# A change to a kernel

A Trainium2 kernel in raw Bass. Each change is traced through the code before it is run; then its result is given, and at the end why.

## The inputs

From the reference program:

~~~python
kernel_name = 'mk_macaron_d1_jaxref_r8_cd50b3'
~~~

The reference program's inputs, by name, type and shape:

~~~text
L0_attn_x: float32 [8, 512, 128]
L0_attn_time_mix_k: float32 [1, 1, 128]
L0_attn_time_mix_v: float32 [1, 1, 128]
L0_attn_time_mix_r: float32 [1, 1, 128]
L0_attn_time_decay: float32 [128]
L0_attn_time_first: float32 [128]
L0_attn_Wk: float32 [128, 128]
L0_attn_Wv: float32 [128, 128]
L0_attn_Wr: float32 [128, 128]
L0_attn_Wo: float32 [128, 128]
L0_ffn_gate_w: float32 [128, 8]
L0_ffn_w1: float32 [8, 128, 512]
L0_ffn_w3: float32 [8, 128, 512]
L0_ffn_w2: float32 [8, 512, 128]
~~~

## The kernel

This version passes the check below. Parts that the changes do not touch are left out, as marked.

~~~python
from collections import Counter, namedtuple
from contextlib import ExitStack
import concourse.bass as bass
from concourse import mybir
ALU = mybir.AluOpType
ACT = mybir.ActivationFunctionType
AX = mybir.AxisListType
F32 = mybir.dt.float32
F16 = mybir.dt.float16
BF16 = mybir.dt.bfloat16
I32 = mybir.dt.int32
U8 = mybir.dt.uint8
P = 128
B, S, D = 8, 512, 128
E, F, TOPK = 8, 512, 2
FC = F // P
JU = S // P
FIRST = (2, 2, 2, 2)
SECOND = (3, 3, 2)
UNITS = FIRST + SECOND
R1 = len(FIRST)
RUNS = len(UNITS)
SET = tuple(r % R1 for r in range(RUNS))
SETS = max(SET) + 1
U0 = tuple(sum(UNITS[r // R1 * R1:r]) for r in range(RUNS))
UG = max(UNITS)
JG = UG * JU
T = 128
STEPS = tuple((u * S * TOPK + E * (T - 1)) // T for u in UNITS)
SINGLES = E + 1
PAIRS = tuple((n - SINGLES) // 2 for n in STEPS)
NQ = tuple(n + SINGLES for n in PAIRS)
ROWS = tuple(max(STEPS[g::R1]) * T for g in range(SETS))
START = tuple(sum(STEPS[:r]) for r in range(RUNS + 1))
QSTART = tuple(sum(NQ[:r]) for r in range(RUNS + 1))
TILES = START[RUNS]
assert all(n == 2 * p + SINGLES for n, p in zip(STEPS, PAIRS)) and len(SECOND) <= R1
UPW, DNW = 4 * F // 2, FC * D
WORDS = UPW + DNW
EPS = 1e-5
WS = 64.0
MAGIC = 0x5F3759DF
NEG = -1e30
BIG = 3e38
STEEP = 60.0
XSLOTS = 3
SLOTS = 3
YSLOTS = 4
RING = 6
SKEW = 3
NORM = ("stats", "rsqrt", "norm", "hi", "lo", "turn", "xnT", "logits", "keep")
MIX = ("combine", "mstats", "mrsqrt", "mnorm", "hi_m", "lo_m", "turn_m", "xT", "pk", "k", "pv", "v", "peak", "pr", "r",
       "gaps", "exps", "sum_a", "sum_b", "weigh", "divide", "divide2", "att", "out", "add")
CHOOSE = ("pick", "pick2", "count", "place", "place2", "scatter", "tiles", "weights")
FINISH = ("combine", "write")
MIX_DONE = MIX.index("att") + 1
NEEDS = {"turn": ("norm",), "pv": ("xT",), "pr": ("xT",), "peak": ("k",), "gaps": ("peak",), "sum_a": ("exps", "v"),
         "sum_b": ("exps",), "divide": ("weigh", "r"), "scatter": ("place2",), "tiles": ("place2",),
         "weights": ("pick2",)}
HOLDS = [("turn", "A", "xnT"), ("turn_m", "A", "xT"), ("pv", "A", "v"), ("out", "A", "add"), ("count", "A", "place2"),
         ("logits", "B", "keep"), ("pk", "B", "k"), ("pr", "B", "r"), ("count", "B", "place"),
         ("xnT", "xnT", "keep"), ("pick", "routing", "weights"), ("peak", "gaps", "exps"), ("exps", "exps", "weigh"),
         ("sum_a", "sums", "att")]
WORK = {"dve": {"combine": 2.6, "stats": 1.3, "mstats": 1.3, "rsqrt": 2.2, "mrsqrt": 2.2, "lo": 0.7, "lo_m": 0.7,
                "peak": 2.0, "gaps": 1.4, "sum_a": 1.9, "sum_b": 1.9, "weigh": 1.4, "divide": 1.6, "divide2": 1.8,
                "att": 1.6, "add": 0.7, "pick": 1.7, "pick2": 1.8, "place": 2.3, "place2": 2.0, "tiles": 0.9,
                "weights": 0.2},
        "act": {"norm": 1.7, "mnorm": 1.7, "hi": 0.6, "hi_m": 0.6, "xnT": 0.6, "keep": 0.2, "xT": 1.0, "k": 0.6,
                "v": 0.6, "r": 0.6, "exps": 4.3},
        "pe": {"turn": 0.45, "logits": 0.9, "turn_m": 0.85, "pk": 1.3, "pv": 1.3, "pr": 1.3, "count": 0.9, "out": 0.9},
        "sp": {"write": 0.0, "scatter": 0.0}}
ENGINE = {step: eng for eng in WORK for step in WORK[eng]}
UP, TURN, DOWN, COPY_T, COPY_Y, SILU, H = 0.67, 0.055, 0.92, 0.3, 0.28, 0.6, 0.69
HOP, LAND, SEND, LOAD = 0.1, 2.6, 1.1, 2.3
SLIP = {"dve": 7.0, "act": 4.1, "pe": 1.4}
SPACE = 1.5
EARLY = -1
LEAD = 2
def tile_of(t):
    run = max(r for r in range(RUNS) if START[r] <= t)
    i = t - START[run]
    if i < 2 * PAIRS[run]:
        return QSTART[run] + i // 2, i % 2, 2
    return QSTART[run] + i - PAIRS[run], 0, 1
TILE_OF = [tile_of(t) for t in range(TILES)]
FIRST_STEP = [next(t for t in range(TILES) if TILE_OF[t][0] == q) for q in range(QSTART[RUNS])]
def last_step(q):
    return FIRST_STEP[q] + TILE_OF[FIRST_STEP[q]][2] - 1
class Chain:
    def __init__(self, steps, run, unit, due, start, follows=()):
        self.steps, self.run, self.unit, self.due, self.start = steps, run, unit, due, start
        self.follows, self.ends = list(follows), {}
    def next(self):
        return self.steps[len(self.ends)] if len(self.ends) < len(self.steps) else None
    def end(self):
        return self.ends.get(self.steps[-1])
class Clock:
    def __init__(self):
        self.free = dict.fromkeys(("pe", "act", "dve", "sp", "pool"), 0.0)
        self.h, self.y, self.rT, self.turned = {}, {}, {}, {}
        self.rows = {0: 0.0}
        self.turn(0, 0.0)
    def turn(self, q, at):
        run, n = max(r for r in range(RUNS) if QSTART[r] <= q), TILE_OF[FIRST_STEP[q]][2]
        at = max(at, self.rows[run], self.rT.get(q - 1, 0.0))
        at += 2 * n * TURN
        self.free["act"] = self.rT[q] = max(self.free["act"], at + HOP) + n * COPY_T
        return at
    def tile(self, t):
        q, half, _ = TILE_OF[t]
        up1 = max(self.free["pe"], self.rT[q] + HOP, self.h.get(t - 2, 0.0) + HOP) + UP
        turned = self.turn(q + 1, up1) if t + 1 < TILES and TILE_OF[t + 1][1] == 0 else up1
        up3 = turned + UP
        silu = max(self.free["act"], up1 + HOP) + SILU
        self.h[t] = self.free["dve"] = max(self.free["dve"], silu + HOP, up3 + HOP) + H
        self.free["act"], self.free["pe"] = silu, up3
        if t >= SKEW:
            down = max(up3, self.y.get(t - SKEW - 1, 0.0) + HOP) + DOWN
            self.y[t - SKEW] = max(silu, down + HOP) + COPY_Y
            self.free["act"], self.free["pe"] = self.y[t - SKEW], down
def make_plan():
    chains, mixed, gathered = [], {}, {}
    def chain(*args):
        chains.append(Chain(*args))
        return chains[-1]
    def route(run, normed):
        chain(CHOOSE, run, 0, (START[run], 0), 0.0, normed)
    never = 1e9
    route(1, [])
    for run in range(2, R1):
        route(run, [chain(NORM, run, b, (START[run], 1), 0.0) for b in range(UNITS[run])])
    for g in range(R1):
        for b in range(UNITS[g]):
            u = U0[g] + b
            need = next(r for r in range(R1, RUNS) if U0[r] <= u < U0[r] + UNITS[r])
            mixed[u] = gathered[g, b] = chain(MIX, g, b, (START[need], 2 + u), never)
        for run in range(R1, RUNS):
            if U0[run] + UNITS[run] in range(U0[g] + 1, U0[g] + UNITS[g] + 1):
                route(run, [chain(NORM, run, b, (START[run], 1), 0.0, [mixed[U0[run] + b]])
                            for b in range(UNITS[run])])
    for run in range(R1, RUNS - 1):
        for b in range(UNITS[run]):
            gathered[run, b] = chain(FINISH, run, b, (START[min(run + 2, RUNS - 1)], 3), never)
    plan, first, one = [], range(UNITS[0]), range(UNITS[1])
    def soon(run, *steps):
        plan.extend((EARLY, step, run, b) for step, b in steps)
    soon(0, *(("stats", b) for b in first), ("rsqrt", 0), ("split", 0))
    soon(0, *((step, b) for b in first for step in ("norm", "turn")[:2 - min(b, 1)]))
    soon(0, ("xnT", 0), ("hi", 0), ("lo", 0), ("split", 1))
    for b in first:
        soon(0, *((step, b + 1) for step in ("turn", "hi", "lo") if b + 1 in first), ("logits", b), ("keep", b))
        soon(0, *((step, b + 1) for step in ("xnT",) if b + 1 in first))
    soon(0, ("split", 2), *((step, 0) for step in CHOOSE))
    soon(1, *(("stats", b) for b in one), ("rsqrt", 0))
    soon(0, ("split", 3), ("split", 4))
    soon(1, *((step, b) for b in one for step in ("norm", "turn", "xnT", "hi", "lo", "logits", "keep")))
    soon(0, *(("split", e) for e in range(5, E)))
    clock, transfers, waiting = Clock(), [], []
    free, held, freed = clock.free, {}, {}
    normed = []
    left = {run: UNITS[run] * JU * TOPK for run in range(1, RUNS)}
    def ready(c):
        step, ends = c.next(), c.ends
        lane = [other for other in chains[:chains.index(c)] if other.steps is c.steps]
        if step is None or c.start == never or any(len(other.ends) <= len(ends) for other in lane):
            return None
        times = [c.start] + [ends[need] for need in NEEDS.get(step, c.steps[max(len(ends) - 1, 0):len(ends)])
                             if need in ends]
        if not ends:
            times += [other.end() for other in c.follows]
        if step == "xT":
            times += [other.ends.get("att") for other in lane[:-1]]
        if step == "keep":
            times += [other.ends.get("pick2") for other in chains if other.steps is CHOOSE and other.run < c.run]
        if step in ("norm", "mnorm") and len(normed) >= XSLOTS:
            old = normed[-XSLOTS]
            times.append(old.ends.get("lo_m" if old.steps is MIX else "turn"))
        takes = [what for first, what, _ in HOLDS if first == step]
        frees = [what for _, what, last in HOLDS if last == step]
        times += [freed.get(what, 0.0) if what in frees or held.get(what) is None else None for what in takes]
        if any(t is None for t in times):
            return None
        return max(times) + HOP
    def put(c, tile, at):
        step = c.next()
        eng = ENGINE[step]
        free[eng] = c.ends[step] = max(free[eng], at) + WORK[eng][step]
        plan.append((tile, step, c.run, c.unit))
        if step in ("norm", "mnorm"):
# ... lines 190 to 198 left out
    def ask(at, due, name, run, units):
        waiting.append([due, at, name, run, [(b, j, c) for b in units for j in range(JU) for c in range(TOPK)]])
    def send(tile, until):
        while True:
            now = [w for w in waiting if w[1] <= until and not (w[2] == "gather" and any(
                c.next() == "combine" for c in chains if c.unit == w[4][0][0] and gathered.get((c.run, c.unit)) is c
                and c.run < w[3]))]
            at = max([free["pool"]] + [min((w[1] for w in now), default=until)])
            if not now or at >= until:
                return
            due, asked, name, run, many = first = min(now)
            free["pool"] = max(free["pool"], asked) + SPACE
            transfers.append((tile, name, run, *many.pop(0)))
            if name == "scatter":
                left[run] -= 1
                if not left[run]:
                    clock.rows[run] = free["pool"] + LAND + LOAD
            if not many:
                waiting.remove(first)
                if name == "gather":
                    gathered[run, transfers[-1][3]].start = free["pool"] + LAND
    def choose(limits):
        best = None
        for c in chains:
# ... lines 223 to 226 left out
            eng = ENGINE[step]
            start = max(free[eng], at)
            if limits and eng in limits and start + WORK[eng][step] > limits[eng] and not (
                    start <= free[eng] + 0.05 and free[eng] <= limits[eng] - SLIP[eng] + 0.6):
                continue
            late = start - (free[eng] if limits else 0.0)
            key = (late > 0.15 if limits else start - min(c.due[0] > tile + LEAD, 1) * -1.0, c.due, chains.index(c))
            if best is None or key < best[0]:
                best = key, c, at
        return best and best[1:]
    for tile in range(TILES):
        clock.tile(tile)
        for run in range(RUNS - 1):
            if tile == START[run + 1] + SKEW:
                for b in range(UNITS[run]):
                    ask(free["pe"] + LAND, tile + (8 if run < R1 else 60) + b, "gather", run, [b])
                    plan.append((tile, "gather", run, b))
        send(tile, free["pe"])
        begun = free["pe"]
        limits = {"dve": begun + SLIP["dve"], "act": begun + SLIP["act"], "pe": begun + SLIP["pe"]}
        found = choose(limits)
        while found:
            put(found[0], tile, found[1])
            found = choose(limits)
        while any(tile >= START[run] - LEAD and left[run] for run in left) or (
                tile == TILES - 1 and any(c.next() for c in chains)):
            found, sent = choose(None), len(transfers)
            if found:
                put(found[0], tile, found[1])
            send(tile, 1e8)
            assert found or len(transfers) > sent
    last = [(TILES, step, RUNS - 1, b) for step in ("gather", "combine", "write") for b in range(UNITS[-1])]
    return plan + last, transfers, clock
PLAN, TRANSFERS, _ = make_plan()
def count(steps, upto):
    order = [p[1:] for p in PLAN if p[1] in steps]
    return order.index(upto) + 1
def run_of(t):
    return max(r for r in range(RUNS) if START[r] <= t)
def wait(eng, sem, value):
    if not isinstance(value, int) or value > 0:
        eng.wait_ge(sem, value)
def in_order(tile, step, before_tiles=None):
    for _, name, run, b in (p for p in PLAN if p[0] == EARLY):
        step(name, run, b)
    if before_tiles:
        before_tiles()
    for t in range(TILES):
        tile(t)
        for _, name, run, b in (p for p in PLAN if p[0] == t):
            step(name, run, b)
def last_steps(step):
    for _, name, run, b in (p for p in PLAN if p[0] == TILES):
        step(name, run, b)
def macaron_kernel(nc, x, channel_vecs, att_w, gate, w1, w3, w2, out):
    with ExitStack() as ctx:
        def sb(name, shape, dt=F32):
            return ctx.enter_context(nc.sbuf_tensor(name, shape, dt))
        def ps(name, shape, dt=F32):
            return ctx.enter_context(nc.psum_tensor(name, shape, dt))
        def sem(name):
            return ctx.enter_context(nc.semaphore(name))
        rows_in = [nc.dram_tensor(f"rows_in{g}", (ROWS[g], 2 * D), F16, kind="Internal").ap() for g in range(SETS)]
        rows_out = [nc.dram_tensor(f"rows_out{g}", (ROWS[g], D), F32, kind="Internal").ap() for g in range(SETS)]
# ... lines 291 to 306 left out
        e_desc = sb("e_desc", [P, JG, E])
        t_iota = sb("t_iota", [P, max(PAIRS + (SINGLES,)), E])
        stats = sb("stats", [P, JU, 6])
        mv = sb("mv", [P, B, JU, 2])
# ... lines 311 to 324 left out
        chosen = sb("chosen", [P, JG, E], BF16)
        one_s = sb("one_s", [P, E])
        nei = sb("nei", [P, 3, E], I32)
        kp = sb("kp", [P, 2, E])
        pc = sb("pc", [P, 1 + E])
        sc = sb("sc", [P, 1 + E])
        ne = sb("ne", [P, 5, E])
        tcmp = sb("tcmp", [P, max(NQ), E])
        teid = sb("teid", [P, max(NQ)])
        slotf = sb("slotf", [P, TOPK, JG])
        slot = sb("slot", [P, 2, B * JU], I32)
        wts = sb("wts", [P, 2, B * JU])
        ed = sb("ed", [P, 2, JG])
        eid = sb("eid", [P, QSTART[RUNS]], I32)
        rin = sb("rin", [P, SLOTS, 2, 2 * D], F16)
        rT = sb("rT", [P, 2, 2, 2 * T], F16)
        sil = sb("sil", [P, 2, FC * T])
        h = sb("h", [P, RING, FC * T])
        yrow = sb("yrow", [P, YSLOTS, D])
        yg = sb("yg", [P, UG, TOPK, JU, D])
        xT = sb("xT", [P, 2, 2, S + 2], F16)
        kk = sb("kk", [P, 2, S])
        vv = sb("vv", [P, 2, S])
        tr = sb("tr", [P, 2, S])
        stage_w = shared[:].rearrange("p (a k f) -> p a k f", a=2, k=E)
        used = [0]
        def part(cols):
            used[0] += cols
            return shared[:, used[0] - cols:used[0]]
        pp, aa, bb = (part(S + 1) for _ in range(3))
        dd, mn, e1, kv, num, den, tm, att = (part(S) for _ in range(8))
        mxx, e2 = (part(2 * S).rearrange("p (a s) -> p a s", a=2) for _ in range(2))
        pa = [ps(f"pa{q}", [P, FC * T]) for q in range(2)]
        pb = [ps(f"pb{q}", [P, FC * T]) for q in range(2)]
        pT = ps("pT", [P, 2, 2 * T], F16)
        py = ps("py", [P, D])
        bkA = ps("bkA", [P, S])
        bkB = ps("bkB", [P, S])
        s_x = [sem(f"x_in{g}") for g in range(R1)]
        s_gate = sem("gate_in")
        s_vecs = sem("vecs_in")
        s_attw = sem("att_w_in")
        s_stage = [sem(f"stage_in{i}") for i in range(E)]
        s_w2 = sem("w2_in")
        s_zrow = sem("zrow_made")
        s_fill = [sem(f"rows_zeroed{g}") for g in range(SETS)]
        s_rest = [sem(f"more_rows_zeroed{g}") for g in range(SETS)]
        s_const = sem("const_made")
        s_uphi = sem("up_hi_made")
        s_uplo = sem("up_lo_made")
        s_qf = sem("qkv_folded")
        s_qhi = sem("qkv_hi_made")
        s_qlo = sem("qkv_lo_made")
        s_wexp = sem("decay_exp_made")
        s_chain = sem("dve_chain")
        s_rstd = sem("rstd_made")
        s_xn = sem("xn_made")
        s_hi = sem("parts_hi_made")
        s_lo = sem("parts_lo_made")
        s_afull = sem("bankA_full")
        s_aread = sem("bankA_read")
        s_bfull = sem("bankB_full")
        s_bread = sem("bankB_read")
        s_chosen = sem("chosen_made")
        s_ed = sem("gap_exp_made")
        s_slots = sem("slots_made")
        s_eid = sem("tile_experts_made")
        s_scat = [sem(f"scattered{g}") for g in range(SETS)]
        s_rin = [sem(f"tile_in{i}") for i in range(SLOTS)]
        s_turn = sem("tile_turned")
        s_rT = sem("tile_copied")
# ... lines 396 to 399 left out
        s_y = sem("down_done")
        s_yrow = sem("y_copied")
        s_yst = [sem(f"y_stored{i}") for i in range(YSLOTS)]
        s_gat = [sem(f"gathered{b}") for b in range(UG)]
        s_comb = sem("combined")
# ... lines 405 to 411 left out
        A_STEPS = ("turn", "turn_m", "pv", "out", "count")
        B_STEPS = ("logits", "pk", "pr", "count")
        NORMS = ("norm", "mnorm")
        RSQRTS = ("rsqrt", "mrsqrt")
        SPLITS = {"norm": "hi", "mnorm": "hi_m"}
        def units(run, b):
            u = U0[run] + b
            return u, slice(u * JU, (u + 1) * JU)
        def xn_slot(name, run, b):
            return (count(NORMS, (name, run, b)) - 1) % XSLOTS
        xv = x.rearrange("b (j p) d -> p (b j) d", p=P)
        def load_x(queue, g):
            js = slice(U0[g] * JU, (U0[g] + UNITS[g]) * JU)
            queue.dma_start(xres[:, js, :], xv[:, js, :]).then_inc(s_x[g], 16)
        def fill(queue, g, start, end, filled):
            rows = rows_in[g][start:end, :].rearrange("(r p) c -> p r c", p=P)
            queue.dma_start(rows, zrow[:, None, :].to_broadcast([P, (end - start) // P, 2 * D])).then_inc(filled[g], 16)
        @block.sync
        def _(sp):
            ov = out.rearrange("b (j p) d -> p (b j) d", p=P)
            def stage(e):
                for n, a in enumerate((w1, w3)):
                    sp.dma_start(stage_w[:, n, e, :], a[e, :, :]).then_inc(s_stage[e], 16)
            load_x(sp, 0)
            sp.dma_start(gate_w[:], gate).then_inc(s_gate, 16)
            sp.dma_start(vecs[:], channel_vecs).then_inc(s_vecs, 16)
            stage(0)
            stage(1)
            load_x(sp, 1)
            for e in range(2, E):
                stage(e)
            sp.wait_ge(s_zrow, 1)
            fill(sp, 0, 0, STEPS[0] * T, s_fill)
            sp.dma_start(att_raw[:], att_w).then_inc(s_attw, 16)
            for e in range(E):
                sp.dma_start(ffn_w[:, e, UPW:WORDS].rearrange("p (c d) -> p c d", d=D),
                             w2[e, :, :].rearrange("(c p) d -> p c d", p=P)).then_inc(s_w2, 16)
            def load(q):
                t = FIRST_STEP[q]
                run, n = run_of(t), TILE_OF[t][2]
                if t == START[run]:
                    sp.wait_ge(s_scat[SET[run]], 16 * TOPK * JU * sum(UNITS[SET[run]:run + 1:R1]))
                wait(sp, s_turn, q - SLOTS + 1)
                at = (t - START[run]) * T
                sp.dma_start(rin[:, q % SLOTS, 0:n, :],
                             rows_in[SET[run]][at:at + n * T, :].rearrange("(n p) c -> p n c", p=P)
                             ).then_inc(s_rin[q % SLOTS], 16)
            def store(t):
                run = run_of(t)
                at = (t - START[run]) * T
                sp.wait_ge(s_yrow, t + 1)
                sp.dma_start(rows_out[SET[run]][at:at + T, :], yrow[:, t % YSLOTS, :]
                             ).then_inc(s_yst[t % YSLOTS], 16)
            def step(name, run, b):
                if name == "write":
                    u, js = units(run, b)
                    sp.wait_ge(s_comb, count(("combine",), ("combine", run, b)))
                    sp.dma_start(ov[:, js, :], xres[:, js, :]).then_inc(s_out, 16)
            for q in range(SLOTS):
                load(q)
            for t in range(TILES + SKEW + 1):
                if t < TILES and TILE_OF[t][1] == 0 and TILE_OF[t][0] + SLOTS < QSTART[RUNS]:
                    load(TILE_OF[t][0] + SLOTS)
                if t > SKEW:
                    store(t - SKEW - 1)
                for _, name, run, b in (p for p in PLAN if p[0] == t < TILES):
                    step(name, run, b)
            last_steps(step)
            sp.wait_ge(s_out, 16 * B)
        @block.gpsimd
        def _(pool):
            pool.memset(ident[:], 0.0).then_inc(s_const, 1)
            pool.memset(upper[:], 0.0).then_inc(s_const, 1)
            pool.wait_ge(s_const, 2)
            pool.affine_select(out=ident[:], in_=ident[:], compare_op=ALU.not_equal, fill=1.0, base=0,
                               pattern=[[-1, P]], channel_multiplier=1).then_inc(s_const, 1)
            pool.affine_select(out=upper[:], in_=upper[:], compare_op=ALU.is_ge, fill=1.0, base=0,
                               pattern=[[-1, P]], channel_multiplier=1).then_inc(s_const, 1)
            pool.wait_ge(s_const, 4)
            pool.tensor_copy(ident16[:], ident[:]).then_inc(s_const, 1)
            pool.iota(e_desc[:], [[0, JG], [-1, E]], E, 0, allow_small_or_imprecise_dtypes=True).then_inc(s_const, 1)
            pool.iota(t_iota[:], [[1, max(PAIRS + (SINGLES,))], [0, E]], 0, 0, allow_small_or_imprecise_dtypes=True).then_inc(s_const, 1)
            def scatter(run, b, j, c):
                g = SET[run]
                at = (U0[run] + b) * JU + j
                if (b, j, c) == (0, 0, 0):
                    pool.wait_ge(s_slots, run + 1)
                    pool.wait_ge(s_lo, max(count(("lo", "lo_m"), ("lo", run, i)) for i in range(UNITS[run])))
                    pool.wait_ge(s_fill[g], 16)
                    if run >= R1 and ROWS[g] > STEPS[g] * T:
                        pool.wait_ge(s_rest[g], 16)
                pool.indirect_dma_start(
                    rows_in[g][:], bass.IndirectOffsetOnAxis(ap=slot[:, c, at:at + 1], axis=0),
                    parts[:, at, :], None).then_inc(s_scat[g], 16)
            def gather(run, b, j, c):
                at = (U0[run] + b) * JU + j
                if (b, j, c) == (0, 0, 0):
                    for k in range(YSLOTS):
                        pool.wait_ge(s_yst[k], 16 * len(range(k, START[run + 1], YSLOTS)))
                if (j, c) == (0, 0):
                    before = [p[1:] for p in PLAN if p[1] == "gather" and p[3] == b]
                    at_b = before.index(("gather", run, b))
                    if at_b:
                        pool.wait_ge(s_comb, count(("combine",), ("combine", before[at_b - 1][1], b)))
                pool.indirect_dma_start(
                    yg[:, b, c, j, :], None, rows_out[SET[run]][0:STEPS[run] * T, :],
                    bass.IndirectOffsetOnAxis(ap=slot[:, c, at:at + 1], axis=0)).then_inc(s_gat[b], 16)
            def every(run, units):
                return [(run, b, j, c) for b in units for j in range(JU) for c in range(TOPK)]
            for one in every(0, range(UNITS[0])):
                scatter(*one)
            for gate, name, *one in TRANSFERS:
                wait(pool, s_h, gate)
                if name == "scatter":
                    scatter(*one)
                else:
                    gather(*one)
            for one in every(RUNS - 1, range(UNITS[-1])):
                gather(*one)
        @block.scalar
        def _(act):
            act.wait_ge(s_vecs, 16)
            act.activation(wdec[:, 0:1], vecs[:, 3:4], ACT.Exp).then_inc(s_wexp, 1)
            def split(e):
                act.wait_ge(s_stage[e], 32)
                act.activation(up_w[:, e, 0::2, :], stage_w[:, :, e, :], ACT.Copy, scale=WS).then_inc(s_uphi, 1)
            def split_mix():
                act.wait_ge(s_qf, 1)
                act.activation(qkv_w[:, :, 0, :], qkv_f[:], ACT.Copy, scale=WS).then_inc(s_qhi, 1)
            def copy_T(q):
                n = TILE_OF[FIRST_STEP[q]][2] * T
                act.wait_ge(s_turn, q + 1)
                if q >= 2:
                    act.wait_ge(s_up3, last_step(q - 2) + 1)
                act.activation(rT[:, q % 2, :, 0:n], pT[:, :, 0:n], ACT.Copy).then_inc(s_rT, 1)
            def copy_y(t):
                act.wait_ge(s_y, t + 1)
                wait(act, s_yst[t % YSLOTS], 16 * (t // YSLOTS))
                act.activation(yrow[:, t % YSLOTS, :], py[:], ACT.Copy).then_inc(s_yrow, 1)
            def tile(t):
                if t + 1 < TILES and TILE_OF[t + 1][1] == 0:
                    copy_T(TILE_OF[t + 1][0])
                act.wait_ge(s_up1, t + 1)
                act.activation(sil[:, t % 2, :], pa[t % 2][:], ACT.Silu, scale=1.0 / WS).then_inc(s_sil, 1)
                if t >= SKEW:
                    copy_y(t - SKEW)
            def normalise(name, run, b):
                u, js = units(run, b)
                i, at = count(NORMS, (name, run, b)), xn_slot(name, run, b)
                scale = "mrsqrt" if name == "mnorm" else "rsqrt"
                act.wait_ge(s_rstd, count(RSQRTS, (scale, run, 0 if (scale, run < 2) == ("rsqrt", True) else b)))
                if i > XSLOTS:
                    order = [p[1:] for p in PLAN if p[1] in NORMS]
                    old, orun, ob = order[i - XSLOTS - 1]
                    act.wait_ge(s_lo, count(("lo", "lo_m"), ("lo" if old == "norm" else "lo_m", orun, ob)))
                    if old == "norm":
                        act.wait_ge(s_afull, count(A_STEPS, ("turn", orun, ob)))
                for j in range(JU):
                    ins = act.activation(xn[:, at, j, :], xres[:, js, :][:, j, :], ACT.Identity,
                                         bias=shift[:, u, j:j + 1], scale=rstd[:, u, j:j + 1])
                ins.then_inc(s_xn, 1)
            def step(name, run, b):
                u, js = units(run, b)
                me = (name, run, b)
                if name == "split":
                    split(b)
                if name in NORMS:
                    normalise(name, run, b)
                if name in ("hi", "hi_m"):
                    src = ("norm" if name == "hi" else "mnorm", run, b)
                    act.wait_ge(s_xn, count(NORMS, src))
                    act.activation(parts[:, js, 0:D], xn[:, xn_slot(*src), :, :], ACT.Copy).then_inc(s_hi, 1)
                if name == "xnT":
                    act.wait_ge(s_afull, count(A_STEPS, ("turn", run, b)))
                    wait(act, s_bfull, count(("xnT",), me) and last_logits(run, b))
                    act.activation(xnT[:], bkA[:], ACT.Copy).then_inc(s_aread, 1)
                if name == "keep":
                    act.wait_ge(s_bfull, count(B_STEPS, ("logits", run, b)))
                    wait(act, s_chosen, run)
                    act.activation(logit[:, b * JU:(b + 1) * JU, :],
                                   bkB[:, 0:JU * E].rearrange("p (j e) -> p j e", e=E), ACT.Copy).then_inc(s_bread, 1)
                if name == "count":
                    act.wait_ge(s_chosen, run + 1)
                    jg = JU * UNITS[run]
                    act.activation(ed[:, 0, 0:jg], ed[:, 1, 0:jg], ACT.Tanh, scale=0.5).then_inc(s_ed, 1)
                if name == "xT":
                    act.wait_ge(s_afull, count(A_STEPS, ("turn_m", run, b)))
                    act.activation(xT[:, u % 2, :, 2:S + 2], bkA[:].bitcast(F16).rearrange("p (h s) -> p h s", h=2),
                                   ACT.Copy).then_inc(s_aread, 1)
                if name == "k":
                    act.wait_ge(s_bfull, count(B_STEPS, ("pk", run, b)))
                    wait(act, s_att, count(("att",), ("att", run, b)) - 2)
                    act.activation(kk[:, u % 2, :], bkB[:], ACT.Copy, scale=1.0 / WS).then_inc(s_bread, 1)
                if name == "v":
                    act.wait_ge(s_afull, count(A_STEPS, ("pv", run, b)))
                    act.activation(vv[:, u % 2, :], bkA[:], ACT.Copy, scale=0.5 / WS).then_inc(s_aread, 1)
                if name == "r":
                    act.wait_ge(s_bfull, count(B_STEPS, ("pr", run, b)))
                    act.activation(tr[:, u % 2, :], bkB[:], ACT.Tanh, scale=0.5 / WS).then_inc(s_bread, 1)
                if name == "exps":
                    act.wait_ge(s_min, count(("gaps",), ("gaps", run, b)))
                    wait(act, s_sums, count(("weigh",), ("weigh", run, b)) - 1)
                    act.activation(e1, mn, ACT.Exp)
                    act.activation(e2[:], mxx[:], ACT.Exp, scale=-1.0).then_inc(s_exp, 1)
            def last_logits(run, b):
                i = count(("logits",), ("logits", run, b))
                order = [p[1:] for p in PLAN if p[1] == "logits"]
                return count(B_STEPS, order[i - 2]) if i >= 2 else 0
            def before_tiles():
                act.wait_ge(s_zrow, 1)
                for g in range(2, R1):
                    load_x(act, g)
                for g in range(1, R1):
                    fill(act, g, 0, STEPS[g] * T, s_fill)
                for g in range(SETS):
                    if ROWS[g] > STEPS[g] * T:
                        fill(act, g, STEPS[g] * T, ROWS[g], s_rest)
                copy_T(0)
                split_mix()
            in_order(tile, step, before_tiles=before_tiles)
            for t in range(TILES - SKEW, TILES):
                copy_y(t)
        @block.vector
        def _(dve):
            chained = [0]
            def link(ins):
                chained[0] += 1
                ins.then_inc(s_chain, 1)
                dve.wait_ge(s_chain, chained[0])
            dve.memset(zrow[:], 0.0).then_inc(s_zrow, 1)
            dve.memset(ones16[:], 1.0)
            dve.memset(one_s[:], 1.0)
            dve.memset(pc[:, 0:1], 0.0)
            dve.memset(sc[:, 0:1], 0.0)
            dve.memset(wfull[:], 0.0)
            dve.memset(eid[:], 0)
            link(dve.memset(xT[:, :, :, 0:2], 0.0))
            def statistics(run, b):
                u, js = units(run, b)
                for j in range(JU):
                    ins = dve.bn_stats(stats[:, j, :], xres[:, js, :][:, j, :])
                link(ins)
                for j in range(JU):
                    ins = dve.bn_aggr(mv[:, u, j, :], stats[:, j, :])
                link(ins)
            def rsqrt(bs):
                v, r, w = var[:, bs, :], rstd[:, bs, :], nwt[:, bs, :]
                third = 8.0 / 3.0
                link(dve.tensor_scalar(v, mv[:, bs, :, 1], EPS, third * third, ALU.add, ALU.mult))
                link(dve.tensor_scalar(bits[:, bs, :], v.bitcast(I32), 1, None, ALU.logical_shift_right))
                link(dve.tensor_scalar(r.bitcast(I32), bits[:, bs, :], -1.0, float(MAGIC), ALU.mult, ALU.add))
                link(dve.tensor_tensor(w, r, r, ALU.mult))
                link(dve.tensor_tensor(w, w, v, ALU.mult))
                link(dve.scalar_tensor_tensor(w, w, -10.0 / 3.0, w, ALU.add, ALU.mult))
                link(dve.scalar_tensor_tensor(r, w, 5.0, r, ALU.add, ALU.mult))
                link(dve.tensor_tensor(w, r, r, ALU.mult))
# ... lines 668 to 671 left out
            def parts_lo(name, run, b):
                u, js = units(run, b)
                src = ("norm" if name == "lo" else "mnorm", run, b)
                dve.wait_ge(s_xn, count(NORMS, src))
                dve.wait_ge(s_hi, count(("hi", "hi_m"), (SPLITS[src[0]], run, b)))
                dve.tensor_tensor(parts[:, js, D:2 * D], xn[:, xn_slot(*src), :, :], parts[:, js, 0:D],
                                  ALU.subtract).then_inc(s_lo, 1)
            def pick_expert(run, c):
                jg = JU * UNITS[run]
                lg, masked, first, picked = logit[:, 0:jg, :], rt[0][:, 0:jg, :], rt[1][:, 0:jg, :], picks[:, c, 0:jg, :]
                def per_token(v):
                    return v[:, 0:jg, None].to_broadcast([P, jg, E])
                if c == 0:
                    dve.wait_ge(s_const, 7)
                    dve.wait_ge(s_bread, max(count(B_STEPS, ("logits", run, b)) for b in range(UNITS[run])))
                src = masked if c else lg
                link(dve.tensor_reduce(mx[c][:, 0:jg], src, AX.X, ALU.max))
                link(dve.tensor_tensor(first, src, per_token(mx[c]), ALU.is_equal))
                link(dve.tensor_tensor(first, first, e_desc[:, 0:jg, :], ALU.mult))
                link(dve.tensor_reduce(kx[:, 0:jg], first, AX.X, ALU.max))
                link(dve.tensor_tensor(picked, e_desc[:, 0:jg, :], per_token(kx), ALU.is_equal))
                if c == 0:
                    link(dve.scalar_tensor_tensor(masked, picked, -BIG, lg, ALU.mult, ALU.add))
                else:
                    wait(dve, s_ed, run)
                    dve.tensor_tensor(ed[:, 1, 0:jg], mx[1][:, 0:jg], mx[0][:, 0:jg], ALU.subtract)
                    dve.tensor_tensor(chosen[:, 0:jg, :], picks[:, 0, 0:jg, :], picks[:, 1, 0:jg, :],
# ... lines 699 to 719 left out
                def each(i):
                    return ne[:, i, None, :].to_broadcast([P, jg, E])
# ... lines 722 to 732 left out
            def tiles(run):
                np, nq = PAIRS[run], NQ[run]
                dve.tensor_tensor(tcmp[:, 0:np, :], t_iota[:, 0:np, :], pc[:, None, 1:].to_broadcast([P, np, E]),
                                  ALU.is_ge)
                link(dve.tensor_tensor(tcmp[:, np:nq, :], t_iota[:, 0:SINGLES, :],
                                       sc[:, None, 1:].to_broadcast([P, SINGLES, E]), ALU.is_ge))
                te = teid[:, 0:nq]
                link(dve.tensor_reduce(te, tcmp[:, 0:nq, :], AX.X, ALU.add))
                dve.tensor_scalar(eid[:, QSTART[run]:QSTART[run + 1]], te, float(E - 1), float(WORDS), ALU.min,
                                  ALU.mult).then_inc(s_eid, 1)
            def expert_weights(run):
                jg = JU * UNITS[run]
                js = slice(U0[run] * JU, U0[run] * JU + jg)
                dve.wait_ge(s_ed, run + 1)
                half = 0.25 / WS
                dve.tensor_scalar(wts[:, 0, js], ed[:, 0, 0:jg], -half, half, ALU.mult, ALU.add)
                dve.tensor_scalar(wts[:, 1, js], ed[:, 0, 0:jg], half, half, ALU.mult, ALU.add)
            def split(e):
                dve.wait_ge(s_uphi, e + 1)
                dve.scalar_tensor_tensor(up_w[:, e, 1::2, :], stage_w[:, :, e, :], WS, up_w[:, e, 0::2, :],
                                         ALU.mult, ALU.subtract).then_inc(s_uplo, 1)
# ... lines 754 to 769 left out
            def split_mix():
                dve.wait_ge(s_qf, 1)
                dve.wait_ge(s_qhi, 1)
                dve.scalar_tensor_tensor(qkv_w[:, :, 1, :], qkv_f[:], WS, qkv_w[:, :, 0, :],
                                         ALU.mult, ALU.subtract).then_inc(s_qlo, 1)
            def tile(t):
                dve.wait_ge(s_sil, t + 1)
                dve.wait_ge(s_up3, t + 1)
                if t >= RING:
                    dve.wait_ge(s_y, last_step(TILE_OF[t - RING][0]) + 1)
                dve.tensor_tensor(h[:, t % RING, :], sil[:, t % 2, :], pb[t % 2][:], ALU.mult).then_inc(s_h, 1)
            def combine(run, b):
                u, js = units(run, b)
# ... lines 783 to 793 left out
            def step(name, run, b):
# ... lines 795 to 820 left out
                if name == "peak":
                    dve.wait_ge(s_bread, count(B_STEPS, ("pk", run, b)))
                    link(dve.tensor_tensor_scan(pp[:, 1:], wfull[:], k, NEG, ALU.add, ALU.max))
                    link(dve.scalar_tensor_tensor(dd, pp[:, 0:S], vecs[:, 4:5], k, ALU.subtract, ALU.subtract))
                if name == "gaps":
                    wait(dve, s_exp, count(("exps",), ("exps", run, b)) - 1)
                    dve.tensor_scalar(mn, dd, wdec[:, 1:2], 0.0, ALU.add, ALU.min)
                    dve.tensor_scalar(mxx[:, 0, :], dd, -STEEP, None, ALU.max)
                    dve.tensor_scalar(mxx[:, 1, :], dd, wdec[:, 1:2], 0.0, ALU.add, ALU.max).then_inc(s_min, 1)
                if name == "sum_a":
                    dve.wait_ge(s_exp, count(("exps",), ("exps", run, b)))
# ... lines 832 to 854 left out
                    dve.tensor_tensor(xres[:, js, :], xres[:, js, :], bkA[:].rearrange("p (j d) -> p j d", d=D),
                                      ALU.add).then_inc(s_aread, 1)
                    dve.wait_ge(s_aread, at)
            def tile_and_mix(t):
                tile(t)
                if t == 1:
                    split_mix()
            in_order(tile_and_mix, step, before_tiles=weights)
            last_steps(step)
        @block.tensor
        def _(pe):
            pe.wait_ge(s_const, 7)
            weight_bytes = ffn_w[:].rearrange("p e w -> p (e w)").bitcast(U8)
            def turn_tile(q):
                pe.wait_ge(s_rin[q % SLOTS], 16 * (q // SLOTS + 1))
                wait(pe, s_rT, q)
                for n in range(TILE_OF[FIRST_STEP[q]][2]):
                    for part in range(2):
                        mm = pe.transpose(pT[:, part, n * T:(n + 1) * T],
                                          rin[:, q % SLOTS, n, part * D:(part + 1) * D], ident16[:])
                mm.then_inc(s_turn, 1)
            def up(t, bank, w):
                q, half, n = TILE_OF[t]
                cols = n * T
                for i in range(FC // n):
                    c = half * (FC // n) + i
                    for k, (wp, xp) in enumerate(((0, 0), (0, 1), (1, 0))):
                        at = 2 * ((w + wp) * F + c * P)
                        mm = pe.matmul(bank[:, i * cols:(i + 1) * cols],
                                       weight_bytes[:, bass.ds(experts[q] * 4 + at, 2 * P)].bitcast(F16),
                                       rT[:, q % 2, xp, 0:cols], start=(k == 0), stop=(k == 2))
                return mm
            def down(t):
                q, block, n = TILE_OF[t]
                cols, per = n * T, FC // n
                wait(pe, s_yrow, t)
                for c in range(FC):
                    w = weight_bytes[:, bass.ds(experts[q] * 4 + 4 * (UPW + c * D), 4 * D)].bitcast(F32)
                    at = c % per * cols + block * T
                    mm = pe.matmul(py[:], h[:, (FIRST_STEP[q] + c // per) % RING, at:at + T], w, start=(c == 0),
                                   stop=(c == FC - 1))
                mm.then_inc(s_y, 1)
            experts = {}
            def load_experts(run):
                pe.wait_ge(s_eid, run + 1)
                _, found = nc.values_load_multi_w_load_instructions(
                    eid[0:1, QSTART[run]:QSTART[run + 1]], engines=(mybir.EngineType.PE,), min_val=0,
                    max_val=(E - 1) * WORDS,
                    skip_runtime_bounds_check_because="tiles() writes a count of experts, at most E - 1, times WORDS")
                for k in range(NQ[run]):
                    experts[QSTART[run] + k] = found[k]
            def tile(t):
                q, half, _ = TILE_OF[t]
                if t in START:
                    load_experts(run_of(t))
                if half == 0:
                    pe.wait_ge(s_rT, q + 1)
                wait(pe, s_h, t - 1)
                up(t, pa[t % 2], 0).then_inc(s_up1, 1)
                if t + 1 < TILES and TILE_OF[t + 1][1] == 0:
                    turn_tile(TILE_OF[t + 1][0])
                up(t, pb[t % 2], 2).then_inc(s_up3, 1)
                if t >= SKEW:
                    down(t - SKEW)
            def bank_free(s_read, uses):
                wait(pe, s_read, uses - 1)
            def project(u, i, bank):
                n = 0
                for f, start in ((i, 2), (3 + i, 1)):
                    for wp, xp in ((0, 0), (0, 1), (1, 0)):
                        mm = pe.matmul(bank[:], qkv_w[:, f, wp, :], xT[:, u % 2, xp, start:start + S],
                                       start=(n == 0), stop=(n == 5))
                        n += 1
                return mm
            def step(name, run, b):
                u, js = units(run, b)
# ... lines 931 to 935 left out
                if name == "turn":
                    pe.wait_ge(s_xn, count(NORMS, ("norm", run, b)))
                    for j in range(JU):
                        mm = pe.transpose(bkA[:, j * P:(j + 1) * P], xn[:, xn_slot("norm", run, b), j, :], ident[:])
                    mm.then_inc(s_afull, 1)
                if name == "logits":
                    pe.wait_ge(s_gate, 16)
                    pe.wait_ge(s_aread, count(A_STEPS, ("turn", run, b)))
                    for j in range(JU):
                        mm = pe.matmul(bkB[:, j * E:(j + 1) * E], xnT[:, j * P:(j + 1) * P], gate_w[:],
                                       start=True, stop=True)
                    mm.then_inc(s_bfull, 1)
                if name == "count":
                    pe.wait_ge(s_chosen, run + 1)
                    jg = UNITS[run] * JU
                    flat = chosen[:].rearrange("p j e -> p (j e)")
                    for j in range(jg):
                        mm = pe.matmul(bkB[:, 0:E], ones16[:], flat[:, j * E:(j + 1) * E], start=(j == 0),
                                       stop=(j == jg - 1))
                    mm.then_inc(s_bfull, 1)
                    pe.matmul(bkA[:, 0:jg * E], upper[:], flat[:, 0:jg * E], start=True, stop=False)
                    for j in range(1, jg):
                        mm = pe.matmul(bkA[:, j * E:jg * E], ones16[:], flat[:, 0:(jg - j) * E], start=False,
                                       stop=(j == jg - 1))
                    mm.then_inc(s_afull, 1)
                if name == "turn_m":
                    pe.wait_ge(s_lo, count(("lo", "lo_m"), ("lo_m", run, b)))
                    a16 = bkA[:].bitcast(F16)
                    for part in range(2):
                        for j in range(JU):
                            mm = pe.transpose(a16[:, part * S + j * P:part * S + (j + 1) * P],
                                              parts[:, u * JU + j, part * D:(part + 1) * D], ident16[:])
                    mm.then_inc(s_afull, 1)
                if name == "pk":
                    pe.wait_ge(s_qlo, 1)
# ... lines 971 to 976 left out
                if name == "out":
                    pe.wait_ge(s_att, count(("att",), ("att", run, b)))
                    for j in range(JU):
                        mm = pe.matmul(bkA[:, j * P:(j + 1) * P], att[:, j * P:(j + 1) * P], att_raw[:, 3, :],
                                       start=True, stop=True)
                    mm.then_inc(s_afull, 1)
            def weights_in():
                turn_tile(0)
                pe.wait_ge(s_uplo, E)
                pe.wait_ge(s_w2, 16 * E)
            in_order(tile, step, before_tiles=weights_in)
            pe.wait_ge(s_h, TILES)
            for t in range(TILES - SKEW, TILES):
                down(t)
def kernel(L0_attn_x, L0_attn_time_mix_k, L0_attn_time_mix_v, L0_attn_time_mix_r, L0_attn_time_decay,
           L0_attn_time_first, L0_attn_Wk, L0_attn_Wv, L0_attn_Wr, L0_attn_Wo, L0_ffn_gate_w, L0_ffn_w1,
# ... lines 993 to 1008 left out
    args = [nc.dram_tensor(f"in_{n}", a.shape, mybir.dt.from_np(a.dtype), kind="ExternalInput").ap()
            for n, a in arrays.items()]
    out = nc.dram_tensor("out_0", (B, S, D), F32, kind="ExternalOutput").ap()
# ... lines 1012 to 1015 left out
~~~

## The check

Each version is built for the chip and then run in the instruction-level simulator with its race detector on. The run must end, and the outputs must be finite and agree with the reference within bounds. A version can fail by a data race, a semaphore race, a deadlock, NaN or inf, wrong values, a read of memory that it has not written, or a refusal by the build. The simulator fills memory that was never written with NaN and refuses most reads of bytes that still belong to an earlier tile.

## Change 1, to the kernel above

~~~diff
--- before.py
+++ after.py
@@ -72,7 +72,7 @@
 ENGINE = {step: eng for eng in WORK for step in WORK[eng]}
 UP, TURN, DOWN, COPY_T, COPY_Y, SILU, H = 0.67, 0.055, 0.92, 0.3, 0.28, 0.6, 0.69
 HOP, LAND, SEND, LOAD = 0.1, 2.6, 1.1, 2.3
-SLIP = {"dve": 7.0, "act": 4.1, "pe": 1.4}
+SLIP = {"dve": 6.5, "act": 3.1, "pe": 2.0}
 SPACE = 1.5
 EARLY = -1
 LEAD = 2
@@ -109,15 +109,15 @@
     def tile(self, t):
         q, half, _ = TILE_OF[t]
         up1 = max(self.free["pe"], self.rT[q] + HOP, self.h.get(t - 2, 0.0) + HOP) + UP
+        if t > SKEW:
+            self.free["act"] = self.y[t - SKEW - 1] = max(self.free["act"], self.down + HOP) + COPY_Y
         turned = self.turn(q + 1, up1) if t + 1 < TILES and TILE_OF[t + 1][1] == 0 else up1
         up3 = turned + UP
         silu = max(self.free["act"], up1 + HOP) + SILU
         self.h[t] = self.free["dve"] = max(self.free["dve"], silu + HOP, up3 + HOP) + H
         self.free["act"], self.free["pe"] = silu, up3
         if t >= SKEW:
-            down = max(up3, self.y.get(t - SKEW - 1, 0.0) + HOP) + DOWN
-            self.y[t - SKEW] = max(silu, down + HOP) + COPY_Y
-            self.free["act"], self.free["pe"] = self.y[t - SKEW], down
+            self.free["pe"] = self.down = max(up3, self.y.get(t - SKEW - 2, 0.0) + HOP) + DOWN
 def make_plan():
     chains, mixed, gathered = [], {}, {}
     def chain(*args):
@@ -357,7 +357,7 @@
         pa = [ps(f"pa{q}", [P, FC * T]) for q in range(2)]
         pb = [ps(f"pb{q}", [P, FC * T]) for q in range(2)]
         pT = ps("pT", [P, 2, 2 * T], F16)
-        py = ps("py", [P, D])
+        py = ps("py", [P, 2, D])
         bkA = ps("bkA", [P, S])
         bkB = ps("bkB", [P, S])
         s_x = [sem(f"x_in{g}") for g in range(R1)]
@@ -547,14 +547,14 @@
             def copy_y(t):
                 act.wait_ge(s_y, t + 1)
                 wait(act, s_yst[t % YSLOTS], 16 * (t // YSLOTS))
-                act.activation(yrow[:, t % YSLOTS, :], py[:], ACT.Copy).then_inc(s_yrow, 1)
+                act.activation(yrow[:, t % YSLOTS, :], py[:, t % 2, :], ACT.Copy).then_inc(s_yrow, 1)
             def tile(t):
+                if t > SKEW:
+                    copy_y(t - SKEW - 1)
                 if t + 1 < TILES and TILE_OF[t + 1][1] == 0:
                     copy_T(TILE_OF[t + 1][0])
                 act.wait_ge(s_up1, t + 1)
                 act.activation(sil[:, t % 2, :], pa[t % 2][:], ACT.Silu, scale=1.0 / WS).then_inc(s_sil, 1)
-                if t >= SKEW:
-                    copy_y(t - SKEW)
             def normalise(name, run, b):
                 u, js = units(run, b)
                 i, at = count(NORMS, (name, run, b)), xn_slot(name, run, b)
@@ -629,7 +629,7 @@
                 copy_T(0)
                 split_mix()
             in_order(tile, step, before_tiles=before_tiles)
-            for t in range(TILES - SKEW, TILES):
+            for t in range(TILES - SKEW - 1, TILES):
                 copy_y(t)
         @block.vector
         def _(dve):
@@ -887,11 +887,11 @@
             def down(t):
                 q, block, n = TILE_OF[t]
                 cols, per = n * T, FC // n
-                wait(pe, s_yrow, t)
+                wait(pe, s_yrow, t - 1)
                 for c in range(FC):
                     w = weight_bytes[:, bass.ds(experts[q] * 4 + 4 * (UPW + c * D), 4 * D)].bitcast(F32)
                     at = c % per * cols + block * T
-                    mm = pe.matmul(py[:], h[:, (FIRST_STEP[q] + c // per) % RING, at:at + T], w, start=(c == 0),
+                    mm = pe.matmul(py[:, t % 2, :], h[:, (FIRST_STEP[q] + c // per) % RING, at:at + T], w, start=(c == 0),
                                    stop=(c == FC - 1))
                 mm.then_inc(s_y, 1)
             experts = {}
~~~

### Trace

1. The diff, hunk by hunk.
 - `SLIP`: planner limits for dve, act and pe change. This touches plan placement only.
 - `Clock.tile`: models the y copy one tile later and lets `down` depend on `y[t - SKEW - 2]`.
 - `py`: `[P, D]` becomes `[P, 2, D]` in PSUM, F32.
 - `copy_y`: reads `py[:, t % 2, :]`.
 - ACT `tile`: `copy_y(t - SKEW - 1)` at the top replaces `copy_y(t - SKEW)` at the bottom.
 - ACT tail: starts at `TILES - SKEW - 1`.
 - PE `down`: waits `s_yrow` for `t - 1` instead of `t`, and writes `py[:, t % 2, :]`.

2. Sizes. For 2 units, STEPS = (2048 + 1016) // 128 = 23 and PAIRS = 7. For 3 units they are 31 and 11. So TILES = 4·23 + 31 + 31 + 23 = 177. `START` and the step counts do not depend on `SLIP`.

3. Clock. Is `self.down` set before it is read? It is set from t = 3 (`t >= SKEW`) and first read at t = 4 (`t > SKEW`). `y[t - SKEW - 1]` is written before later tiles ask for it, and `.get` covers the early ones. The plan positions that SP, ACT, DVE and PE use come from the same `PLAN`, and `count` derives semaphore values from that order. The bodies of `put` and `choose` are partly left out, so nothing is claimed about them.

4. Copies covered. In the ACT loop, t = 4 gives `copy_y(0)`, t = 90 gives `copy_y(86)` and t = 176 gives `copy_y(172)`. The tail covers 173 to 176. All 177 copies are issued once and in order, so `s_yrow` still counts tile by tile. SP's `store(t)` waits for `s_yrow` at t + 1, which remains exact.

5. Can the later copy close a cycle? At ACT tile t, `copy_y(t-4)` needs `down(t-4)`, which is at the end of PE tile t-1. That `down` waits for `s_yrow` at t-5, the copies through t-6, the last of which is at ACT tile t-2. `copy_y(t-4)` also waits for `store(t-8)`, which SP issues at its tile t-4. SP may stop earlier in a `load` of a new run's first rows. That load sits about 3 tiles before the run, and it needs scatters whose plan steps end by START - 2. ACT's copies by then need stores from about seven tiles earlier, so no cycle appears. In the tail, `down(174)` waits for 173 copies, meaning through `copy_y(172)`, which the last loop trip issued; `down(175)` needs `copy_y(173)`, the tail's first. That terminates.

6. Same-half reuse of `py`. `down(t)` overwrites half t % 2, last read by `copy_y(t-2)`. `wait(pe, s_yrow, t - 1)` demands t-1 completed copies, tiles 0 to t-2. The bytes are therefore ordered. In the other direction, `copy_y(t)` waits for `s_y` at t + 1, which the last matmul of `down(t)` increments. `yrow` slots are still guarded by `s_yst`.

7. Does `start=(c == 0)` in one half harm the other? `start` corresponds to the first-matmul flag, which clears written-bits over the whole bank but not data. The other half's group finished earlier on PE, and matmuls complete in program order. Its values stay readable, so the sums are not damaged this way.

8. Which bank do the two halves occupy? One half is 128 · 4 = 512 bytes per partition and both are 1024 bytes. A bank is 2048 bytes. The other seven PSUM tensors are `pa` ×2, `pb` ×2, `pT`, `bkA` and `bkB`; with `py` there are eight tensors for eight banks. Doubling `py` fits the space, but its halves share one bank in all 128 partitions. By contrast, `pa` and `pb` were doubled as separate full-bank tensors.

9. The question is whether PE can write one half while ACT reads the other. Take the first such pair.
 - PE tile 3 ends with `down(0)`, which raises `s_y` to 1.
 - ACT tile 4 begins with `copy_y(0)`, a read of bytes 0 to 511 after `s_y >= 1`.
 - PE tile 4 ends with `down(1)`, writing bytes 512 to 1023. Its wait is `wait(pe, s_yrow, 0)`, and the helper emits nothing for 0.

10. Does any other PE wait in tile 4 imply `copy_y(0)`? `pe.wait_ge(s_rT, q + 1)` with q = 2 asks for three copies, and `copy_T(2)` is in ACT tile 3, before `copy_y(0)`. `wait(pe, s_h, 3)` asks for h of tile 2, which needs silu of tile 2, earlier still. No `turn_tile` occurs in tile 4, because tile 5 is a second half. `up(4)` and `up(4, pb)` add no ACT dependence. Planned steps may add waits at some tiles, but the printed tile path has none here.

11. A middle trip gives the same result. At t = 90, `down(87)` waits for 86 copies, tiles 0 to 85. `copy_y(86)` sits at the top of ACT tile 90. The waits on `s_h` at 89 and on `s_rT` for the current q reach only ACT tiles 88 and 89. Even a `turn_tile` of the next q waits for `s_rT` at q_next, meaning copies before that one, so it does not reach ACT tile 90. The tail repeats it: `down(176)` needs copies through 174 while `copy_y(175)` may be reading.

12. Could timing hide it? Two `up` calls, about 1.34 µs in the clock, separate `down(t-1)` from `down(t)`, and the copy takes about 0.28 µs. Yet ACT may first be running planned steps from the previous tile, with `exps` alone at 4.3 µs, so ACT can arrive late. Timing is no ordering in any case. The Trainium skill's PSUM page says a TensorE write and a ScalarE read of one bank × quadrant collide even at disjoint columns, and asks for semaphores by bank. The old `wait(pe, s_yrow, t)` supplied exactly that guard; the new value drops it.

13. Weighing. The copy count, tail, slot reuse and waits close. The unordered PE write against an ACT read in `py`'s single bank stays open at nearly every tile from the first pair on. It should be met as a PSUM bank conflict before any value is compared. The remaining doubt is whether the detector works by bank or only by bytes; by bytes alone the version would pass, since step 6 orders each half.

Verdict before the run: it fails with a data race (chance of passing: 30 in 100).

### Result

The version failed with a data race.

~~~text
PsumBankConflict: PSUM bank conflict (core 0): PE WRITE(py) and the earlier Activation READ(py) both use PSUM bank 5, partitions 0-31, and nothing orders them: the earlier instruction is Activation instruction #55 and engine PE is only synchronized with Activation instructions through #52.
Prior Instruction I-1870 : ACT Activation wait:S[down_done]>=1 out=[dt.float32@yrow_set:[[512, 128], [1, 128]]] in=[dt.float32@py_set:[[256, 128], [1, 128]], 0, 1, 0] func=ActivationFunctionType.Copy  update:S[y_copied]++1
Current Instruction I-6246 :  PE Matmult out=[dt.float32@py_set+128:[[256, 128], [1, 128]]] in=[dt.float32@ffn_w_set:R[PE_tmp_6183][[12288, 128], [1, 128]], dt.float32@h_set+128:[[3072, 128], [1, 128]]] start_tensor_calc=True stop_tensor_calc=False tile_size=(128, 128) tile_position=(0, 0) 
~~~

## Trying a fix

Step 9's pair is the one reported: Activation #55, waiting for `down_done` >= 1, is `copy_y(0)`; the PE write at `py_set+128` with `start_tensor_calc=True` opens `down(1)` in bank 5. PE's Activation knowledge ends at #52. `wait(pe, s_yrow, t - 1)` must demand `t` copies again.

~~~diff
--- before.py
+++ after.py
@@ -888,5 +888,5 @@
                 q, block, n = TILE_OF[t]
                 cols, per = n * T, FC // n
-                wait(pe, s_yrow, t - 1)
+                wait(pe, s_yrow, t)
                 for c in range(FC):
                     w = weight_bytes[:, bass.ds(experts[q] * 4 + 4 * (UPW + c * D), 4 * D)].bitcast(F32)
~~~

`down(t)` now follows `copy_y(t - 1)`, so the single bank is never read and written unordered. At PE tile 4, `down(1)` needs the copy at the top of ACT tile 4, which needs only `down(0)` from PE tile 3; in the tail, `down(174)` needs `copy_y(173)`, fed by tile 176. No cycle appears. The delayed copy stays. The new plan, untested past the first pair, and left-out waits carry the remaining risk. Chance of passing: 87 in 100.

The patched version passed the check.

The run confirms that the restored wait closes the conflict and that the build and simulated run end cleanly; the patched version was not run on a chip. It cures the fault and gives up the overlap of `down(t)` with `copy_y(t - 1)`, so a single half of `py` would be enough, although odd tiles still use the second. `self.y.get(t - SKEW - 2, 0.0)` still plans for the looser wait. "needs only `down(0)`" is too narrow: Activation's earlier work precedes that copy too.

## Why change 1 failed

The rule is by bank and 32-partition quadrant, not by byte. `py = ps("py", [P, 2, D])` puts both 512-byte halves in one bank, and before the change `wait(pe, s_yrow, t)` held each write behind every earlier copy.

A run on a chip can be harmed too. The Trainium skill's PSUM page says a TensorE write against a ScalarE read of one bank and quadrant, disjoint columns included, raises `PSUM_COLLISION`, and colliding reads mostly return wrong data. That needs the accesses to overlap in time; no run shows it here.

The trace in hindsight. The forecast of a data race was right, and for the real cause. Steps 8, 9, 10 and 12 decided it and hold: the shared bank, the first unordered pair, the absence of another printed wait, and the lost guard.

The result settles step 13's doubt, since the detector works by bank. Step 5's claim that scatters end by START - 2 leaned on the partly left-out planner; the patched version ran to its end, which fits its finding of no cycle but does not prove each part of it. Step 13's "nearly every tile" rests on the printed waits traced in steps 10 and 11, not on the run, because the message shows only the first pair.

To carry over. When a PSUM accumulator is split into two halves and the writer's wait is loosened by one, check whether the halves share a 2 KiB bank on the same 32-partition quadrant; if they do, a TensorE write to one half and a ScalarE or VectorE access to the other must still be ordered.
